# A change to a kernel

A Trainium2 kernel in Tile for eight cores. Each change is traced through the code before it is run; then its result is given, and at the end why.

## The inputs

From the reference program:

~~~python
kernel_name = 'mk_flamingo_gated_d2_seqx_r4_02be8a'
~~~

The reference program's inputs, by name, type and shape, before any split over the cores:

~~~text
x: bfloat16 [4, 512, 256]
ctx_1024: bfloat16 [4, 64, 256]
g_xattn: bfloat16 [2]
g_ffn: bfloat16 [2]
L0_xattn_Wq: bfloat16 [256, 256]
L0_xattn_Wk: bfloat16 [256, 256]
L0_xattn_Wv: bfloat16 [256, 256]
L0_xattn_Wo: bfloat16 [256, 256]
L0_ffn_gate_w: bfloat16 [8, 256]
L0_ffn_W1: bfloat16 [8, 256, 1024]
L0_ffn_b1: bfloat16 [8, 1024]
L0_ffn_W2: bfloat16 [8, 1024, 256]
L0_ffn_b2: bfloat16 [8, 256]
L0_ffn_sW1: bfloat16 [256, 1024]
L0_ffn_sb1: bfloat16 [1024]
L0_ffn_sW2: bfloat16 [1024, 256]
L0_ffn_sb2: bfloat16 [256]
L1_xattn_Wq: bfloat16 [256, 256]
L1_xattn_bq: bfloat16 [256]
L1_xattn_Wk: bfloat16 [256, 256]
L1_xattn_bk: bfloat16 [256]
L1_xattn_Wv: bfloat16 [256, 256]
L1_xattn_bv: bfloat16 [256]
L1_xattn_ln_gamma: bfloat16 [256]
L1_xattn_ln_beta: bfloat16 [256]
L1_ffn_Wr: bfloat16 [256, 8]
L1_ffn_W1: bfloat16 [8, 256, 1024]
L1_ffn_b1: bfloat16 [8, 1024]
L1_ffn_W2: bfloat16 [8, 1024, 256]
L1_ffn_b2: bfloat16 [8, 256]
~~~

## The kernel

This version passes the check below. Parts that the changes do not touch are left out, as marked.

~~~python
import concourse.bass as bass
import concourse.tile as tile
from concourse import mybir
from concourse.replica_groups import get_cc_xor_peer_info
F32 = mybir.dt.float32
BF = mybir.dt.bfloat16
U32 = mybir.dt.uint32
ALU = mybir.AluOpType
ACT = mybir.ActivationFunctionType
AX = mybir.AxisListType
I32 = mybir.dt.int32
PE, AC = mybir.EngineType.PE, mybir.EngineType.Activation
NE = 8
NB = 11
NS = 8
EPS = 1e-5
WARM0 = 16
def input_shard_spec():
    return {
        "x": (("core_a", "core_b"), "hbm", None),
        "ctx_1024": (("core_a", "core_b"), None, None),
    }
def kernel(tc, ins, outs):
# ... lines 24 to 26 left out
    with ExitStack() as st:
        cp = st.enter_context(tc.sbuf_pool(name="const", bufs=1))
        wk = st.enter_context(tc.sbuf_pool(name="work", bufs=2))
        hp = st.enter_context(tc.sbuf_pool(name="hid", bufs=3))
        ps = st.enter_context(tc.psum_pool(name="ps", bufs=1))
        def pst(shape, dt, tag, bufs):
            return ps.tile(shape, dt, name=tag, tag=tag, bufs=bufs)
        ones = cp.tile([128, 256], BF, name="ones")
        nc.vector.memset(ones[:], 1.0)
        def keep_warm(n):
            p = pst([128, 256], F32, "Y", 2)
            for _ in range(n):
                nc.tensor.matmul(p[:], lhsT=ones[:, 0:128], rhs=ones[:], start=True, stop=True)
        keep_warm(WARM0)
        ident = cp.tile([128, 128], BF, name="ident")
# ... lines 42 to 44 left out
        gt = cp.tile([128, 4], BF, name="gt")
        nc.gpsimd.dma_start(out=gt[:, 0:2], in_=ins["g_xattn"][None, :].to_broadcast([128, 2]))
        x_bf = cp.tile([128, 2, 256], BF, name="x_bf")
        ctx_sb = cp.tile([64, 256], BF, name="ctx_sb")
        def loadw(nm, eng):
            t = cp.tile([128, 2, 256], BF, name=nm, tag="wnat", bufs=4)
            eng.dma_start(out=t[:], in_=ins[nm].rearrange("(k p) d -> p k d", p=128))
            return t
# ... lines 53 to 58 left out
        sW = cp.tile([128, 8, 512], BF, name="sW", tag="t8")
# ... lines 60 to 64 left out
        rowsB = cp.tile([128, 128], BF, name="rowsB")
# ... lines 66 to 69 left out
        b1 = [cp.tile([8, 1024], BF, name=f"b1_{l}") for l in range(2)]
        b2 = [cp.tile([9, 256], BF, name=f"b2_{l}") for l in range(2)]
        wall = {}
        def loadall(l, u):
            wall[l, u] = t = cp.tile([128, 8, 2048], BF, name=f"wall_{l}_{u}")
            if u == 1:
                nc.sync.dma_start(out=t[:].rearrange("p e (k f) -> p (e k) f", k=2),
                                  in_=ins[f"L{l}_ffn_W1"].rearrange("e (k p) f -> p (e k) f", p=128))
            else:
                nc.sync.dma_start(out=t[:].rearrange("p e (c d) -> p (e c) d", c=8),
                                  in_=ins[f"L{l}_ffn_W2"].rearrange("e (c p) d -> p (e c) d", p=128))
# ... lines 81 to 89 left out
        bkb = cp.tile([64, 256], BF, name="bkb")
        nc.sync.dma_start(out=bkb[:], in_=ins["L1_xattn_bk"][None, :].to_broadcast([64, 256]))
        bvb = cp.tile([64, 256], BF, name="bvb")
        nc.sync.dma_start(out=bvb[:], in_=ins["L1_xattn_bv"][None, :].to_broadcast([64, 256]))
        gam = cp.tile([128, 256], BF, name="gam")
        nc.sync.dma_start(out=gam[:], in_=ins["L1_xattn_ln_gamma"][None, :].to_broadcast([128, 256]))
        bet = cp.tile([128, 256], BF, name="bet")
        nc.sync.dma_start(out=bet[:], in_=ins["L1_xattn_ln_beta"][None, :].to_broadcast([128, 256]))
        wr = cp.tile([128, 2, 8], BF, name="wr")
# ... lines 99 to 104 left out
        iota8 = cp.tile([128, 8], F32, name="iota8")
        nc.gpsimd.iota(iota8[:], pattern=[[1, 8]], base=0, channel_multiplier=0, allow_small_or_imprecise_dtypes=True)
        iotaP = cp.tile([128, 1], F32, name="iotaP")
        nc.gpsimd.iota(iotaP[:], pattern=[[0, 1]], base=0, channel_multiplier=1, allow_small_or_imprecise_dtypes=True)
        mhalf = cp.tile([128, 2], F32, name="mhalf")
        nc.gpsimd.memset(mhalf[:], -0.5)
        bm16 = cp.tile([128, 8, 16], F32, name="bm16")
        nc.gpsimd.memset(bm16[:], 1.0)
        nc.gpsimd.affine_select(out=bm16[:], in_=bm16[:], pattern=[[-16, 8], [0, 16]], compare_op=ALU.is_ge,
                                fill=0.0, base=0, channel_multiplier=1)
        nc.gpsimd.affine_select(out=bm16[:], in_=bm16[:], pattern=[[16, 8], [0, 16]], compare_op=ALU.is_ge,
                                fill=0.0, base=15, channel_multiplier=-1)
        iota128 = cp.tile([128, 128], BF, name="iota128")
        nc.gpsimd.iota(iota128[:], pattern=[[1, 128]], base=0, channel_multiplier=0, allow_small_or_imprecise_dtypes=True)
        iotaN = cp.tile([128, NB], F32, name="iotaN")
        nc.gpsimd.iota(iotaN[:], pattern=[[-128, NB]], base=2048, channel_multiplier=0, allow_small_or_imprecise_dtypes=True)
        iotaB = cp.tile([128, NB], F32, name="iotaB")
        nc.gpsimd.iota(iotaB[:], pattern=[[1, NB]], base=0, channel_multiplier=0, allow_small_or_imprecise_dtypes=True)
        upper = cp.tile([128, 128], BF, name="upper")
        nc.gpsimd.memset(upper[:], 1.0)
        nc.gpsimd.affine_select(out=upper[:], in_=upper[:], pattern=[[1, 128]], compare_op=ALU.is_gt,
                                fill=0.0, base=0, channel_multiplier=-1)
        DV = mybir.EngineType.DVE
        ordered = tc.manual_schedule(engines={PE, AC, DV})
        ordered.__enter__()
        warm = cp.tile([128, 1], F32, name="warm")
        nc.scalar.activation(warm[:], ones[:, 0:1], ACT.Gelu)
        tg = cp.tile([128, 4], F32, name="tg")
        tgh = cp.tile([128, 1], F32, name="tgh")
        def copy(eng, dst, src):
            (nc.vector.tensor_copy if eng == "v" else nc.scalar.copy)(dst, src)
        def transp(dst, src_list, eng, rows=128):
            n = len(src_list)
            p = pst([128, n, 128], BF, "tp", 2)
            for i, s in enumerate(src_list):
                nc.tensor.transpose(p[:, i, 0:rows], s, ident[0:rows, 0:rows])
            copy(eng, dst, p[:, :, 0:rows])
        def rstd(mv, nm):
            rs = cp.tile([128, 2], F32, name=f"rs_{nm}")
            ve = wk.tile([128, 2], F32, name="ve", tag="ve")
            nc.vector.tensor_scalar(ve[:], mv[:, :, 1], EPS, None, op0=ALU.add)
            nc.gpsimd.tensor_tensor(rs[:], ve[:], mhalf[:], op=ALU.pow)
            return rs
        def ln_stats(srcs, nm):
            mv = wk.tile([128, 2, 2], F32, name="mv", tag="mv")
            st6 = wk.tile([128, 2, 6], F32, name="bst", tag="bst")
            for i in range(2):
                nc.vector.bn_stats(st6[:, i, :], srcs[i])
            for i in range(2):
                nc.vector.bn_aggr(mv[:, i, :], st6[:, i, :])
            return mv, rstd(mv, nm)
        ctxT = cp.tile([128, 2, 64], BF, name="ctxT")
        transp(ctxT[:], [ctx_sb[:, 0:128], ctx_sb[:, 128:256]], "v", rows=64)
        def wT(w, e0, e1):
            t = cp.tile([128, 2, 256], BF, name="wT", tag="wT", bufs=3)
            for k in range(2):
                transp(t[:, k, :].rearrange("p (j o) -> p j o", j=2),
                       [w[:, j, 128 * k:128 * k + 128] for j in range(2)], e0 if k == 0 else e1)
            return t
        at16 = cp.tile([128, 8192], BF, name="at16", tag="t16")
        def proj(wt, tag):
            p = pst([128, 2, 64], F32, tag, 2)
            for j in range(2):
                for k in range(2):
                    nc.tensor.matmul(p[:, j, :], lhsT=wt[:, k, 128 * j:128 * j + 128], rhs=ctxT[:, k, :],
                                     start=(k == 0), stop=(k == 1))
            return p
        kbd, vbd = (at16[:, o:o + 1024].rearrange("p (j h s) -> p j h s", j=2, h=8) for o in (0, 1024))
        KW = at16[:, 2048:4096].rearrange("p (k j f) -> p k j f", k=2, j=2)
        VW = at16[:, 4096:6144].rearrange("p (q d) -> p q d", q=8)
        wk0T = wT(wk0, "v", "s")
        pk = proj(wk0T, "Y")
        mv, rs = ln_stats([x_bf[:, i, :] for i in range(2)], "a0")
# ... lines 178 to 182 left out
        vT = cp.tile([128, 2, 64], F32, name="vT")
# ... lines 184 to 187 left out
        xnk = cp.tile([128, 2, 256], BF, name="xn", tag="xn", bufs=2)
        xnT = cp.tile([128, 2, 256], BF, name="xnT", tag="xnT", bufs=2)
        for i in range(2):
            nc.vector.tensor_scalar(xnk[:, i, :], x_bf[:, i, :], mv[:, i, 0:1], rs[:, i:i + 1],
                                    op0=ALU.subtract, op1=ALU.mult)
        def make_KW(j):
            for k in range(2):
                p = pst([128, 512], F32, "A", 2)
                nc.tensor.matmul(p[:], lhsT=wq0[:, j, 128 * k:128 * k + 128], rhs=kbd[:, j].rearrange("p h s -> p (h s)"),
                                 start=True, stop=True)
                copy("v" if k == 0 else "s", KW[:, k, j, :], p[:])
# ... lines 199 to 204 left out
        vsum = cp.tile([128, 2], F32, name="vsum")
        nc.vector.tensor_reduce(vsum[:], vT[:], axis=AX.X, op=ALU.add)
        vsb = cp.tile([128, 2, 128], BF, name="vsb")
        nc.vector.tensor_copy(vsb[:], vsum[:, :, None].to_broadcast([128, 2, 128]))
        nc.vector.tensor_scalar(tgh[:], tg[:, 0:1], 0.5, None, op0=ALU.mult)
        sgT = cp.tile([128, 8, 256], BF, name="sgT", tag="h4")
        def scores(q):
            p = pst([128, 2, 256], F32, "A", 2)
            for u in range(2):
                pr = 2 * q + u
                j, hh = pr // 4, pr % 4
                for k in range(2):
                    nc.tensor.matmul(p[:, u, :], lhsT=KW[:, k, j, 128 * hh:128 * hh + 128], rhs=xnT[:, k, :],
                                     start=(k == 0), stop=(k == 1))
            nc.scalar.activation(sgT[:, 2 * q:2 * q + 2, :], p[:], ACT.Tanh, scale=0.125)
        def values(q):
            p = pst([128, 2, 256], F32, "Y", 2)
            for u in range(2):
                pr = 2 * q + u
                j, hh = pr // 4, pr % 4
                nc.tensor.matmul(p[:, u, :], lhsT=vbd[:, j].rearrange("p h s -> p (h s)")[:, 128 * hh:128 * hh + 128],
                                 rhs=wo0T[:, j, :], start=True, stop=True)
            nc.vector.tensor_scalar(VW[:, 2 * q:2 * q + 2, :], p[:], tgh[:], None, op0=ALU.mult)
        x1 = cp.tile([128, 2, 256], F32, name="x1", tag="xres", bufs=2)
        ao = [pst([128, 256], F32, "acc", 2) for i in range(2)]
        def attend(q):
            for pr in (2 * q, 2 * q + 1):
                for i in range(2):
                    nc.tensor.matmul(ao[i][:], lhsT=sgT[:, pr, 128 * i:128 * i + 128], rhs=VW[:, pr, :],
                                     start=(pr == 0), stop=(pr == 7))
# ... lines 235 to 246 left out
        xc = cp.tile([128, 2, 256], F32, name="xc", tag="xres", bufs=2)
# ... lines 248 to 250 left out
        bTs = cp.tile([128, 128], F32, name="bTs")
        gateT = cp.tile([128, 2, 8], BF, name="gateT")
        transp(bTs[:, None, :], [rowsB[:]], "s")
        nc.gpsimd.tensor_copy(gateT[:], bTs[:, 10:26].rearrange("p (k e) -> p k e", k=2))
        bqT = cp.tile([128, 2], BF, name="bqT")
# ... lines 256 to 259 left out
        keep_warm(8)
        def x_make0(i):
            nc.vector.tensor_tensor(x1[:, i, :], xc[:, i, :], ao[i][:], op=ALU.add)
        M1 = cp.tile([128, 2, 256], BF, name="M1")
        bqB = cp.tile([128, 256], F32, name="bqB")
        gamt = cp.tile([128, 256], F32, name="gamt")
        x1b = cp.tile([128, 2, 256], F32, name="x1b")
        def l1_context():
            wts = []
            for nm, w in (("wk1T", wk1), ("wv1T", wv1)):
                t = cp.tile([128, 2, 256], BF, name="wT", tag="wT", bufs=3)
                for k in range(2):
                    transp(t[:, k, :].rearrange("p (j o) -> p j o", j=2),
                           [w[:, j, 128 * k:128 * k + 128] for j in range(2)], "v")
                    yield
                wts.append(t)
            kv1 = []
            for nm, wt, bb in (("k1", wts[0], bkb), ("v1", wts[1], bvb)):
                p = pst([64, 256], F32, "tp", 2)
                for k in range(2):
                    nc.tensor.matmul(p[:], lhsT=ctxT[:, k, :], rhs=wt[:, k, :], start=(k == 0), stop=(k == 1))
                t = cp.tile([64, 256], BF, name=nm)
                nc.vector.tensor_tensor(t[:], p[:], bb[:], op=ALU.add)
                kv1.append(t)
                yield
            yield
            kvp = pst([128, 2, 128], F32, "tp", 2)
            for j in range(2):
                nc.tensor.matmul(kvp[:, j, :], lhsT=kv1[0][:, 128 * j:128 * j + 128], rhs=kv1[1][:, 128 * j:128 * j + 128],
                                 start=True, stop=True)
            kvbd = cp.tile([128, 2, 128], BF, name="kvbd")
            for j in range(2):
                nc.vector.scalar_tensor_tensor(kvbd[:, j, :], kvp[:, j, :], 0.25, bm16[:].rearrange("p a b -> p (a b)"),
                                               op0=ALU.mult, op1=ALU.mult)
            yield
            yield
            for k in range(2):
                mp = pst([128, 256], F32, "tp", 2)
                for j in range(2):
                    nc.tensor.matmul(mp[:, 128 * j:128 * j + 128], lhsT=wq1[:, j, 128 * k:128 * k + 128],
                                     rhs=kvbd[:, j, :], start=True, stop=True)
                nc.vector.tensor_copy(M1[:, k, :], mp[:])
                nc.vector.tensor_tensor(M1[:, k, 128 * k:128 * k + 128], mp[:, 128 * k:128 * k + 128], ident[:], op=ALU.add)
                yield
            yield
            cs = pst([128, 256], F32, "tp", 2)
            for k in range(2):
                nc.tensor.matmul(cs[:], lhsT=ones[:, 0:128], rhs=M1[:, k, :], start=(k == 0), stop=(k == 1))
            for k in range(2):
                nc.vector.scalar_tensor_tensor(M1[:, k, :], cs[:], -1.0 / 256, M1[:, k, :], op0=ALU.mult, op1=ALU.add)
            yield
            bqp = pst([128, 2, 128], F32, "tp", 2)
            for j in range(2):
                nc.tensor.matmul(bqp[:, j, :], lhsT=bqT[:, j:j + 1].to_broadcast([128, 128]), rhs=kvbd[:, j, :],
                                 start=True, stop=True)
            nc.vector.tensor_copy(bqB[:], bqp[:].rearrange("p a b -> p (a b)"))
            nc.gpsimd.tensor_scalar(gamt[:], gam[:], tg[:, 1:2], None, op0=ALU.mult)
            bett = cp.tile([128, 256], F32, name="bett")
            nc.gpsimd.tensor_scalar(bett[:], bet[:], tg[:, 1:2], None, op0=ALU.mult)
            for i in range(2):
                nc.gpsimd.tensor_tensor(x1b[:, i, :], x1[:, i, :], bett[:], op=ALU.add)
            yield
        hS = cp.tile([128, 8, 256], BF, name="hS", tag="h4")
        def moe(l, x_in, lag, x_make=None, extra=iter(())):
            xn = cp.tile([128, 2, 256], BF, name="xn", tag="xn", bufs=2)
            xT = cp.tile([128, 2, 256], BF, name="xnT", tag="xnT", bufs=2)
            mv = wk.tile([128, 2, 2], F32, name="mv", tag="mv")
            for i in range(2):
                if x_make is not None:
                    x_make(i)
                st6 = wk.tile([128, 6], F32, name="bst", tag="bst")
                nc.vector.bn_stats(st6[:], x_in[:, i, :])
                nc.vector.bn_aggr(mv[:, i, :], st6[:])
                nc.vector.tensor_scalar(xn[:, i, :], x_in[:, i, :], mv[:, i, 0:1], None, op0=ALU.subtract)
                transp(xT[:, :, 128 * i:128 * i + 128], [xn[:, i, 0:128], xn[:, i, 128:256]], "s")
            rs = rstd(mv, f"f{l}")
            rw = gateT if l == 0 else wr
            nb = 9 if l == 0 else 8
            def ct(shape, nm, dt=F32):
                return cp.tile(shape, dt, name=f"{nm}{l}")
            hAll = cp.tile([128, NS, 8, 128], BF, name="hAll", tag="t16")
            acc = [pst([128, 256], F32, "acc", 2) for i in range(2)]
            def adv(g, n=1):
                for _ in range(n):
                    next(g, None)
            def shared():
                xs = cp.tile([128, 2, 256], BF, name="xs", tag="xnT", bufs=2)
                for i in range(2):
                    dg = wk.tile([128, 128], BF, name="dg", tag="dg")
                    nc.scalar.activation(dg[:], ident[:], ACT.Copy, scale=rs[:, i:i + 1])
                    p = pst([128, 2, 128], F32, "Y", 2)
                    for k in range(2):
                        nc.tensor.matmul(p[:, k, :], lhsT=xn[:, i, 128 * k:128 * k + 128], rhs=dg[:], start=True, stop=True)
                    nc.scalar.copy(xs[:, :, 128 * i:128 * i + 128], p[:])
                yield
                for c2 in range(4):
                    p = pst([128, 2, 256], F32, "Y", 2)
                    for u in range(2):
                        c = 2 * c2 + u
                        for k in range(2):
                            nc.tensor.matmul(p[:, u, :], lhsT=sW1[:, k, 128 * c:128 * c + 128], rhs=xs[:, k, :],
                                             start=(k == 0), stop=(k == 1))
                    for u in range(2):
                        c = 2 * c2 + u
                        nc.scalar.activation(hS[:, c, :], p[:, u, :], ACT.Gelu, bias=bTs[:, c:c + 1])
                    yield
                for c in range(8):
                    for i in range(2):
                        nc.tensor.matmul(acc[i][:], lhsT=hS[:, c, 128 * i:128 * i + 128], rhs=sW2[:, c, :],
                                         start=(c == 0), stop=False)
                    yield
            gs = shared() if l == 0 else iter(())
            lp = pst([128, 2, 8], F32, "tp", 2)
            for i in range(2):
                for k in range(2):
                    nc.tensor.matmul(lp[:, i, :], lhsT=xT[:, k, 128 * i:128 * i + 128], rhs=rw[:, k, :],
                                     start=(k == 0), stop=(k == 1))
            keep_warm(4 if l == 0 else 6)
            mx = ct([128, 2, 8], "mx")
            mi = ct([128, 2, 8], "mi", U32)
            for i in range(2):
                nc.vector.max(mx[:, i, :], lp[:, i, :])
# ... lines 382 to 395 left out
            nc.gpsimd.tensor_tensor(dd[:], mx[:, :, 0:1], mx[:, :, 1:2], op=ALU.subtract)
            nc.gpsimd.tensor_tensor(dd[:, :, 0], dd[:, :, 0], rs[:], op=ALU.mult)
            th = ct([128, 2, 1], "th")
            nc.scalar.activation(th[:], dd[:], ACT.Tanh, scale=0.5)
            ww = ct([128, 2, 2], "ww")
            nc.gpsimd.tensor_scalar(ww[:, :, 0:1], th[:], 0.5, 0.5, op0=ALU.mult, op1=ALU.add)
            nc.gpsimd.tensor_scalar(ww[:, :, 1:2], th[:], -0.5, 0.5, op0=ALU.mult, op1=ALU.add)
            hi = ct([128, 8], "hi")
            nc.vector.tensor_scalar(hi[:], pp[:, 2, :], 128.5, None, op0=ALU.is_gt)
            nbe = ct([128, 8], "nbe")
            nc.vector.scalar_tensor_tensor(nbe[:], pp[:, 2, :], 0.5, hi[:], op0=ALU.is_gt, op1=ALU.add)
            bs9 = ct([128, 9], "bs9")
            nc.gpsimd.memset(bs9[:, 0:1], 0.0)
            nc.vector.tensor_tensor_scan(bs9[:, 1:9], nbe[:], nbe[:], 0.0, op0=ALU.add, op1=ALU.bypass)
            key = ct([128, 2, 8], "key")
            nc.vector.scalar_tensor_tensor(key[:], bs9[:, None, 0:8].to_broadcast([128, 2, 8]), 128.0, pp[:, 0:2, :],
                                           op0=ALU.mult, op1=ALU.add)
            ge = ct([128, NB, 7], "ge")
            nc.vector.tensor_tensor(ge[:], bs9[:, None, 1:8].to_broadcast([128, NB, 7]),
                                    iotaB[:, :, None].to_broadcast([128, NB, 7]), op=ALU.is_le)
            jk = ct([128, 2, 2, 8], "jk")
            nc.vector.tensor_tensor(jk[:], m[:], key[:, :, None, :].to_broadcast([128, 2, 2, 8]), op=ALU.mult)
            eidx = ct([128, NB + 1], "eidx", I32)
            with nc.allow_low_precision("small integer counts"):
                nc.vector.tensor_reduce(eidx[:, 0:NB], ge[:], axis=AX.X, op=ALU.add)
            kk = ct([128, 2, 2], "kk")
            nc.vector.tensor_reduce(kk[:], jk[:], axis=AX.X, op=ALU.add)
            nc.gpsimd.tensor_copy(eidx[:, NB:NB + 1], bs9[:, 8:9])
            oh = ct([8, NB], "oh", BF)
            nc.gpsimd.tensor_scalar(oh[:], eidx[0:8, 0:NB], iotaP[0:8, 0:1], None, op0=ALU.is_equal)
            d = ct([128, 2, 2, NB], "d", I32)
            nc.vector.tensor_tensor(d[:], iotaN[:, None, None, :].to_broadcast([128, 2, 2, NB]),
                                    kk[:, :, :, None].to_broadcast([128, 2, 2, NB]), op=ALU.add)
            nc.vector.tensor_scalar(d[:], d[:], 2047, None, op0=ALU.bitwise_and)
            col = ct([128, 2, NB], "col")
            nc.vector.tensor_tensor(col[:], d[:, :, 0, :], d[:, :, 1, :], op=ALU.min)
            wb = ct([128, 2, 2, NB], "wb")
            nc.gpsimd.tensor_scalar(wb[:], d[:], 127.5, None, op0=ALU.is_lt)
            nc.gpsimd.tensor_tensor(wb[:], wb[:], ww[:, :, :, None].to_broadcast([128, 2, 2, NB]), op=ALU.mult)
            cw = ct([128, 2, NB], "cw")
            nc.gpsimd.tensor_tensor(cw[:], wb[:, :, 0, :], wb[:, :, 1, :], op=ALU.add)
            comb = cp.tile([128, 2, 9], BF, name=f"comb{l}")
            nc.gpsimd.memset(comb[:], 1.0)
            mw = ct([128, 2, 2, 8], "mw")
            nc.gpsimd.tensor_tensor(mw[:], m[:], ww[:, :, :, None].to_broadcast([128, 2, 2, 8]), op=ALU.mult)
            nc.gpsimd.tensor_tensor(comb[:, :, 0:8], mw[:, :, 0, :], mw[:, :, 1, :], op=ALU.add)
            w1f = wall[l, 1][:].rearrange("p e f -> p (e f)")
            w2f = wall[l, 2][:].rearrange("p e f -> p (e f)")
            if l == 0:
                adv(gs, 2)
            else:
                keep_warm(8)
            def load_experts(lo, hi, eng):
                return nc.values_load_multi_w_load_instructions(
                    eidx[0:1, lo:hi], engines=[eng], min_val=0, max_val=7,
                    skip_runtime_bounds_check_because="it counts 7 comparisons, so it is in 0..7")[1]
            ev_pe = load_experts(0, NS, PE)
            nblk = nc.values_load_multi_w_load_instructions(
                eidx[0:1, NB:NB + 1], min_val=0, max_val=NB,
                skip_runtime_bounds_check_because="512 assignments fill at most 11 blocks")[1][0]
            cT = cp.tile([9, 2, 128], BF, name=f"cT{l}")
            def bias_rows():
                cTp = pst([9, 2, 128], BF, "tp", 2)
                for i in range(2):
                    nc.tensor.transpose(cTp[0:nb, i, :], comb[:, i, 0:nb], ident[:])
                nc.vector.tensor_copy(cT[0:nb], cTp[0:nb])
                yield
                for i in range(2):
                    nc.tensor.matmul(acc[i][:], lhsT=cT[0:nb, i, :], rhs=b2[l][0:nb, :], start=(l == 1), stop=False)
                yield
            gb = bias_rows()
            bb = ct([128, 8, NB], "bb")
            def w1_steps(b, epe, hb):
                S = wk.tile([128, 2, 128], BF, name="S", tag="S", bufs=3)
                for i in range(2):
                    nc.vector.tensor_scalar(S[:, i, :], iota128[:], col[:, i, b:b + 1], rs[:, i:i + 1],
                                            op0=ALU.is_equal, op1=ALU.mult)
                yield
                xg = pst([128, 2, 128], F32, "tp", 2)
                for h in range(2):
                    for i in range(2):
                        nc.tensor.matmul(xg[:, h, :], lhsT=xn[:, i, 128 * h:128 * h + 128], rhs=S[:, i, :],
                                         start=(i == 0), stop=(i == 1))
                xgT = wk.tile([128, 2, 128], BF, name="xgT", tag="xgT", bufs=3)
                nc.vector.tensor_copy(xgT[:], xg[:])
                yield
                for c4 in range(2):
                    p = pst([128, 4, 128], F32, "A", 2)
                    for u in range(4):
                        c = 4 * c4 + u
                        for k in range(2):
                            nc.tensor.matmul(p[:, u, :], lhsT=w1f[:, bass.ds(epe * 2048 + (1024 * k + 128 * c), 128)],
                                             rhs=xgT[:, k, :], start=(k == 0), stop=(k == 1))
                        if u == 3:
                            for c in range(4 * c4, 4 * c4 + 4):
                                nc.scalar.activation(hb[:, c, :], p[:, c - 4 * c4, :], ACT.Gelu, bias=bb[:, c, b:b + 1])
                        yield
            def w2_steps(b, epe, hb, stop):
                Sw = wk.tile([128, 2, 128], BF, name="Sw", tag="Sw", bufs=2)
                for i in range(2):
                    nc.vector.tensor_scalar(Sw[:, i, :], iota128[:], col[:, i, b:b + 1], cw[:, i, b:b + 1],
                                            op0=ALU.is_equal, op1=ALU.mult)
                yield
                y = pst([128, 256], F32, "Y", 2)
                for c in range(8):
                    nc.tensor.matmul(y[:], lhsT=hb[:, c, :], rhs=w2f[:, bass.ds(epe * 2048 + 256 * c, 256)],
                                     start=(c == 0), stop=(c == 7))
                    if c == 2:
                        STp = pst([128, 2, 128], BF, "tp", 2)
                        for i in range(2):
                            nc.tensor.transpose(STp[:, i, :], Sw[:, i, :], ident[:])
                        ST = wk.tile([128, 2, 128], BF, name="ST", tag="ST", bufs=2)
                        nc.vector.tensor_copy(ST[:], STp[:])
                    yield
                ysb = wk.tile([128, 256], BF, name="ysb", tag="ysb", bufs=2)
                nc.vector.tensor_copy(ysb[:], y[:])
                yield
                for i in range(2):
                    nc.tensor.matmul(acc[i][:], lhsT=ST[:, i, :], rhs=ysb[:], start=False, stop=stop)
                yield
            g1 = [w1_steps(b, ev_pe[b], hAll[:, b]) for b in range(NS)]
            g2 = [w2_steps(b, ev_pe[b], hAll[:, b], b == NS - 1) for b in range(NS)]
            adv(g1[0], 2)
            bbp = pst([128, 8, NB], F32, "tp", 2)
            for c in range(8):
                nc.tensor.matmul(bbp[:, c, :], lhsT=b1[l][:, 128 * c:128 * c + 128], rhs=oh[:], start=True, stop=True)
            nc.scalar.copy(bb[:], bbp[:])
            adv(g1[1])
            for t in range(NS + lag + 1):
                b2i = t - lag
                if b2i == 0:
                    adv(g2[0])
                for c in range(8):
                    if t < NS:
                        adv(g1[t])
                        adv(gs)
                    if c == 3 and t + 1 < NS:
                        adv(g1[t + 1])
                    if 0 <= b2i < NS:
                        adv(g2[b2i])
                    if c == 5 and t + 2 < NS:
                        adv(g1[t + 2])
                    if c == 5 and 0 <= b2i + 1 < NS and b2i >= 0:
                        adv(g2[b2i + 1])
                    if c == 4 and 0 <= b2i - 1 < NS:
                        adv(g2[b2i - 1])
                    if b2i >= 1 and c % 2 == 1:
                        adv(extra)
                if 0 <= b2i < NS:
                    adv(g2[b2i])
                if t < 2:
                    adv(gb)
            adv(extra, 100)
            with tc.If(nblk > NS):
                e_pe = load_experts(NS, NB, PE)
                for b in range(NS, NB):
                    for _ in w1_steps(b, e_pe[b - NS], hAll[:, b - NS]):
                        pass
                    for _ in w2_steps(b, e_pe[b - NS], hAll[:, b - NS], b == NB - 1):
                        pass
            return acc
        acc = moe(0, x1, lag=4, x_make=x_make0, extra=l1_context())
        every = cp.tile([128, 8, 512], BF, name="every", tag="t8")
        nc.gpsimd.memset(every[:], 0.0)
        x2h = cp.tile([128, 2, 256], BF, name="x2h", tag="xn", bufs=2)
        x2t = cp.tile([128, 2, 256], F32, name="x2t")
        x2b = cp.tile([128, 2, 256], F32, name="x2b", tag="xres", bufs=2)
        xT1 = cp.tile([128, 2, 256], BF, name="xnT", tag="xnT", bufs=2)
        pa = pst([128, 2, 256], F32, "A", 2)
        chain = tc.manual_schedule(engines={mybir.EngineType.Pool})
        chain.__enter__()
        for i in range(2):
            nc.vector.scalar_tensor_tensor(x2h[:, i, :], acc[i][:], tg[:, 2:3], x1[:, i, :], op0=ALU.mult, op1=ALU.add)
        for i in range(2):
            transp(xT1[:, :, 128 * i:128 * i + 128], [x2h[:, i, 0:128], x2h[:, i, 128:256]], "s")
        for i in range(2):
            for k in range(2):
                nc.tensor.matmul(pa[:, i, :], lhsT=xT1[:, k, 128 * i:128 * i + 128], rhs=M1[:, k, :],
                                 start=(k == 0), stop=(k == 1))
        keep_warm(30)
        mv, rs1 = ln_stats([x2h[:, i, :] for i in range(2)], "a1")
        for i in range(2):
            nc.scalar.activation(x2t[:, i, :], acc[i][:], ACT.Copy, scale=tg[:, 2:3])
            nc.gpsimd.tensor_tensor(x2b[:, i, :], x2t[:, i, :], x1b[:, i, :], op=ALU.add)
        w = [wk.tile([128, 256], F32, name="w", tag="w") for i in range(2)]
        for i in range(2):
            nc.vector.scalar_tensor_tensor(w[i][:], pa[:, i, :], rs1[:, i:i + 1], bqB[:], op0=ALU.mult, op1=ALU.add)
        mv, rs2 = ln_stats([w[i][:] for i in range(2)], "b1")
        x3 = cp.tile([128, 2, 256], F32, name="x3", tag="xres", bufs=2)
        for i in range(2):
            nc.vector.scalar_tensor_tensor(w[i][:], w[i][:], mv[:, i, 0:1], gamt[:], op0=ALU.subtract, op1=ALU.mult)
        def x_make1(i):
            nc.vector.scalar_tensor_tensor(x3[:, i, :], w[i][:], rs2[:, i:i + 1], x2b[:, i, :], op0=ALU.mult, op1=ALU.add)
        chain.__exit__(None, None, None)
        acc = moe(1, x3, lag=2, x_make=x_make1)
        mine = cp.tile([128, 2, 256], BF, name="mine", tag="xnT", bufs=2)
# ... lines 592 to 606 left out
        ov = out.rearrange("b (h i p) d -> p (b h) i d", h=2, p=128)
        nc.sync.dma_start(out=ov[:, 0], in_=mine[:])
        for q, (lo, hi) in enumerate(((1, 3), (3, 5), (5, 8))):
# ... lines 610 to 612 left out
~~~

## The check

Each version is built for the chip and then run in the instruction-level simulator with its race detector on. The run must end, and the outputs must be finite and agree with the reference within bounds. A version can fail by a data race, a semaphore race, a deadlock, NaN or inf, wrong values, a read of memory that it has not written, or a refusal by the build. The simulator fills memory that was never written with NaN and refuses most reads of bytes that still belong to an earlier tile. Tile gives a tile its slot at its first write; tiles of one tag take their slots in the order in which the code first writes them, while other ready work may be reordered; a deadlock over slots is found when the kernel is built. The race detector takes semaphore waits and drains, with what follows from them, as order. Queue order serves between TensorE's matmuls and transposes, except in the row-tile case below; on another engine it does not order a compute instruction's write after an earlier compute instruction's read, whatever the distance. It also counts as data races, when nothing orders them, two engines on one PSUM bank and 32-partition quadrant, reads included; two matmuls from different row tiles of one tiling mode into one bank and quadrant; and two Pool instructions in which different Q7 cores both read or both write the same 16 partitions, the cores being counted from each operand's start partition. A wait on an engine's compute instruction covers its earlier compute instructions. Most reads of SBUF or PSUM bytes last written under another tensor's name are refused, padding included.

## Change 1, to the kernel above

~~~diff
--- before.py
+++ after.py
@@ -11,8 +11,8 @@
 I32 = mybir.dt.int32
 PE, AC = mybir.EngineType.PE, mybir.EngineType.Activation
 NE = 8
-NB = 11
-NS = 8
+RING = 4
+MINC = 40
 EPS = 1e-5
 WARM0 = 16
 def input_shard_spec():
@@ -114,12 +114,8 @@
                                 fill=0.0, base=0, channel_multiplier=1)
         nc.gpsimd.affine_select(out=bm16[:], in_=bm16[:], pattern=[[16, 8], [0, 16]], compare_op=ALU.is_ge,
                                 fill=0.0, base=15, channel_multiplier=-1)
-        iota128 = cp.tile([128, 128], BF, name="iota128")
-        nc.gpsimd.iota(iota128[:], pattern=[[1, 128]], base=0, channel_multiplier=0, allow_small_or_imprecise_dtypes=True)
-        iotaN = cp.tile([128, NB], F32, name="iotaN")
-        nc.gpsimd.iota(iotaN[:], pattern=[[-128, NB]], base=2048, channel_multiplier=0, allow_small_or_imprecise_dtypes=True)
-        iotaB = cp.tile([128, NB], F32, name="iotaB")
-        nc.gpsimd.iota(iotaB[:], pattern=[[1, NB]], base=0, channel_multiplier=0, allow_small_or_imprecise_dtypes=True)
+        iota1 = cp.tile([128, 256], BF, name="iota1")
+        nc.gpsimd.iota(iota1[:], pattern=[[1, 256]], base=1, channel_multiplier=0, allow_small_or_imprecise_dtypes=True)
         upper = cp.tile([128, 128], BF, name="upper")
         nc.gpsimd.memset(upper[:], 1.0)
         nc.gpsimd.affine_select(out=upper[:], in_=upper[:], pattern=[[1, 128]], compare_op=ALU.is_gt,
@@ -314,7 +310,7 @@
                                  start=True, stop=True)
             nc.vector.tensor_copy(bqB[:], bqp[:].rearrange("p a b -> p (a b)"))
             nc.gpsimd.tensor_scalar(gamt[:], gam[:], tg[:, 1:2], None, op0=ALU.mult)
-            bett = cp.tile([128, 256], F32, name="bett")
+            bett = cp.tile([128, 256], F32, name="bett", tag="wnat", bufs=4)
             nc.gpsimd.tensor_scalar(bett[:], bet[:], tg[:, 1:2], None, op0=ALU.mult)
             for i in range(2):
                 nc.gpsimd.tensor_tensor(x1b[:, i, :], x1[:, i, :], bett[:], op=ALU.add)
@@ -337,7 +333,7 @@
             nb = 9 if l == 0 else 8
             def ct(shape, nm, dt=F32):
                 return cp.tile(shape, dt, name=f"{nm}{l}")
-            hAll = cp.tile([128, NS, 8, 128], BF, name="hAll", tag="t16")
+            hAll = cp.tile([128, RING, 8, 256], BF, name="hAll", tag="t16")
             acc = [pst([128, 256], F32, "acc", 2) for i in range(2)]
             def adv(g, n=1):
                 for _ in range(n):
@@ -369,6 +365,11 @@
                                          start=(c == 0), stop=False)
                     yield
             gs = shared() if l == 0 else iter(())
+            bb = ct([128, 8, 8], "bb")
+            bbp = pst([128, 8, 8], F32, "Y", 2)
+            for c in range(8):
+                nc.tensor.matmul(bbp[:, c, :], lhsT=b1[l][:, 128 * c:128 * c + 128], rhs=ident[0:8, 0:8], start=True, stop=True)
+            nc.scalar.copy(bb[:], bbp[:])
             lp = pst([128, 2, 8], F32, "tp", 2)
             for i in range(2):
                 for k in range(2):
@@ -400,40 +401,15 @@
             ww = ct([128, 2, 2], "ww")
             nc.gpsimd.tensor_scalar(ww[:, :, 0:1], th[:], 0.5, 0.5, op0=ALU.mult, op1=ALU.add)
             nc.gpsimd.tensor_scalar(ww[:, :, 1:2], th[:], -0.5, 0.5, op0=ALU.mult, op1=ALU.add)
-            hi = ct([128, 8], "hi")
-            nc.vector.tensor_scalar(hi[:], pp[:, 2, :], 128.5, None, op0=ALU.is_gt)
-            nbe = ct([128, 8], "nbe")
-            nc.vector.scalar_tensor_tensor(nbe[:], pp[:, 2, :], 0.5, hi[:], op0=ALU.is_gt, op1=ALU.add)
-            bs9 = ct([128, 9], "bs9")
-            nc.gpsimd.memset(bs9[:, 0:1], 0.0)
-            nc.vector.tensor_tensor_scan(bs9[:, 1:9], nbe[:], nbe[:], 0.0, op0=ALU.add, op1=ALU.bypass)
-            key = ct([128, 2, 8], "key")
-            nc.vector.scalar_tensor_tensor(key[:], bs9[:, None, 0:8].to_broadcast([128, 2, 8]), 128.0, pp[:, 0:2, :],
-                                           op0=ALU.mult, op1=ALU.add)
-            ge = ct([128, NB, 7], "ge")
-            nc.vector.tensor_tensor(ge[:], bs9[:, None, 1:8].to_broadcast([128, NB, 7]),
-                                    iotaB[:, :, None].to_broadcast([128, NB, 7]), op=ALU.is_le)
-            jk = ct([128, 2, 2, 8], "jk")
-            nc.vector.tensor_tensor(jk[:], m[:], key[:, :, None, :].to_broadcast([128, 2, 2, 8]), op=ALU.mult)
-            eidx = ct([128, NB + 1], "eidx", I32)
-            with nc.allow_low_precision("small integer counts"):
-                nc.vector.tensor_reduce(eidx[:, 0:NB], ge[:], axis=AX.X, op=ALU.add)
-            kk = ct([128, 2, 2], "kk")
-            nc.vector.tensor_reduce(kk[:], jk[:], axis=AX.X, op=ALU.add)
-            nc.gpsimd.tensor_copy(eidx[:, NB:NB + 1], bs9[:, 8:9])
-            oh = ct([8, NB], "oh", BF)
-            nc.gpsimd.tensor_scalar(oh[:], eidx[0:8, 0:NB], iotaP[0:8, 0:1], None, op0=ALU.is_equal)
-            d = ct([128, 2, 2, NB], "d", I32)
-            nc.vector.tensor_tensor(d[:], iotaN[:, None, None, :].to_broadcast([128, 2, 2, NB]),
-                                    kk[:, :, :, None].to_broadcast([128, 2, 2, NB]), op=ALU.add)
-            nc.vector.tensor_scalar(d[:], d[:], 2047, None, op0=ALU.bitwise_and)
-            col = ct([128, 2, NB], "col")
-            nc.vector.tensor_tensor(col[:], d[:, :, 0, :], d[:, :, 1, :], op=ALU.min)
-            wb = ct([128, 2, 2, NB], "wb")
-            nc.gpsimd.tensor_scalar(wb[:], d[:], 127.5, None, op0=ALU.is_lt)
-            nc.gpsimd.tensor_tensor(wb[:], wb[:], ww[:, :, :, None].to_broadcast([128, 2, 2, NB]), op=ALU.mult)
-            cw = ct([128, 2, NB], "cw")
-            nc.gpsimd.tensor_tensor(cw[:], wb[:, :, 0, :], wb[:, :, 1, :], op=ALU.add)
+            pos1 = ct([128, 2, 8], "pos1")
+            nc.vector.scalar_tensor_tensor(pos1[:], pp[:, 0:2, :], 1.0, msum[:], op0=ALU.add, op1=ALU.mult)
+            cnt = ct([128, 8], "cnt")
+            cols = ct([128, 8], "cols", I32)
+            nc.vector.tensor_scalar(cols[:], pp[:, 2, :], float(MINC), None, op0=ALU.max)
+            nc.vector.tensor_copy(cnt[:], pp[:, 2, :])
+            off9 = ct([128, 9], "off9")
+            nc.gpsimd.memset(off9[:, 0:1], 0.0)
+            offi = ct([128, 8], "offi", I32)
             comb = cp.tile([128, 2, 9], BF, name=f"comb{l}")
             nc.gpsimd.memset(comb[:], 1.0)
             mw = ct([128, 2, 2, 8], "mw")
@@ -445,14 +421,30 @@
                 adv(gs, 2)
             else:
                 keep_warm(8)
-            def load_experts(lo, hi, eng):
+            def load(src, engines, lo, hi):
                 return nc.values_load_multi_w_load_instructions(
-                    eidx[0:1, lo:hi], engines=[eng], min_val=0, max_val=7,
-                    skip_runtime_bounds_check_because="it counts 7 comparisons, so it is in 0..7")[1]
-            ev_pe = load_experts(0, NS, PE)
-            nblk = nc.values_load_multi_w_load_instructions(
-                eidx[0:1, NB:NB + 1], min_val=0, max_val=NB,
-                skip_runtime_bounds_check_because="512 assignments fill at most 11 blocks")[1][0]
+                    src, engines=engines, min_val=lo, max_val=hi,
+                    skip_runtime_bounds_check_because="counts and running counts of at most 256 and 512 choices")[1]
+            def one_hot(e, marked=True):
+                S = wk.tile([128, 2, 256], BF, name="S", tag="S", bufs=2)
+                for i in range(2):
+                    o, a = S[:, i, :], iota1[:]
+                    if marked:
+                        o, a = o.shape_from_register(dv1[e]), a.shape_from_register(dv1[e])
+                    nc.vector.tensor_scalar(o, a, pos1[:, i, e:e + 1], rs[:, i:i + 1], op0=ALU.is_equal, op1=ALU.mult)
+                return S
+            pe1 = [nc.tensor.shape_register(e) for e in range(8)]
+            ac1 = [nc.scalar.shape_register(e) for e in range(8)]
+            dv1 = [nc.vector.shape_register(e) for e in range(8)]
+            dv2 = [nc.vector.shape_register(8 + e) for e in range(8)]
+            S0 = one_hot(0, marked=False)
+            nv = load(cols[0:1, 0:8], [PE, AC, DV], MINC, 256)
+            for e in (0, 4):
+                r4 = range(e, e + 4)
+                nc.tensor.move_shape(pe1[e:e + 4], [[(1, nv[x])] for x in r4])
+                nc.scalar.move_shape(ac1[e:e + 4], [[(1, nv[x])] for x in r4])
+                nc.vector.move_shape(dv2[e:e + 4], [[(1, nv[x]), (256, 2)] for x in r4])
+                nc.vector.move_shape(dv1[e:e + 4], [[(1, nv[x])] for x in r4])
             cT = cp.tile([9, 2, 128], BF, name=f"cT{l}")
             def bias_rows():
                 cTp = pst([9, 2, 128], BF, "tp", 2)
@@ -464,101 +456,114 @@
                     nc.tensor.matmul(acc[i][:], lhsT=cT[0:nb, i, :], rhs=b2[l][0:nb, :], start=(l == 1), stop=False)
                 yield
             gb = bias_rows()
-            bb = ct([128, 8, NB], "bb")
-            def w1_steps(b, epe, hb):
-                S = wk.tile([128, 2, 128], BF, name="S", tag="S", bufs=3)
-                for i in range(2):
-                    nc.vector.tensor_scalar(S[:, i, :], iota128[:], col[:, i, b:b + 1], rs[:, i:i + 1],
-                                            op0=ALU.is_equal, op1=ALU.mult)
-                yield
-                xg = pst([128, 2, 128], F32, "tp", 2)
+            yc = cp.tile([128, 2, 768], BF, name=f"yc{l}", tag="yc")
+            ST = cp.tile([128, 4, 256], BF, name=f"ST{l}", tag="ST")
+            ov = []
+            def scatter_weights():
+                nc.vector.tensor_tensor_scan(off9[:, 1:9], cnt[:], cnt[:], 0.0, op0=ALU.add, op1=ALU.bypass)
+                nc.vector.tensor_copy(offi[:], off9[:, 0:8])
+                key = ct([128, 2, 8], "key")
+                nc.vector.tensor_tensor(key[:], pos1[:], off9[:, None, 0:8].to_broadcast([128, 2, 8]), op=ALU.add)
+                jk = ct([128, 2, 2, 8], "jk")
+                nc.vector.tensor_tensor(jk[:], m[:], key[:, :, None, :].to_broadcast([128, 2, 2, 8]), op=ALU.mult)
+                kk = ct([128, 2, 2, 2], "kk")
+                nc.vector.tensor_reduce(kk[:, 0], jk[:], axis=AX.X, op=ALU.add)
+                nc.vector.tensor_scalar(kk[:, 1], kk[:, 0], -256.0, None, op0=ALU.add)
+                ov.extend(load(offi[0:1, 0:8], [DV], 0, 512))
+                yield
+                for hf in range(2):
+                    Sw = wk.tile([128, 2, 256], BF, name="Sw", tag="Sw", bufs=1)
+                    for i in range(2):
+                        t1 = wk.tile([128, 256], BF, name="swt", tag="swt", bufs=1)
+                        for k, o in ((0, Sw[:, i, :]), (1, t1[:])):
+                            nc.vector.tensor_scalar(o, iota1[:], kk[:, hf, i, k:k + 1], ww[:, i, k:k + 1],
+                                                    op0=ALU.is_equal, op1=ALU.mult)
+                        nc.vector.tensor_tensor(Sw[:, i, :], Sw[:, i, :], t1[:], op=ALU.add)
+                        yield
+                    for u in range(2):
+                        STp = pst([128, 2, 128], BF, "tp", 2)
+                        for i in range(2):
+                            nc.tensor.transpose(STp[:, i, :], Sw[:, i, 128 * u:128 * u + 128], ident[:])
+                        nc.vector.tensor_copy(ST[:, 2 * hf + u, :], STp[:].rearrange("p i t -> p (i t)"))
+                        yield
+            gw = scatter_weights()
+            def w1_steps(e):
+                hb = hAll[:, e % RING]
+                S = S0 if e == 0 else one_hot(e)
+                yield
+                xg = pst([128, 2, 256], F32, "tp", 2)
                 for h in range(2):
                     for i in range(2):
-                        nc.tensor.matmul(xg[:, h, :], lhsT=xn[:, i, 128 * h:128 * h + 128], rhs=S[:, i, :],
-                                         start=(i == 0), stop=(i == 1))
-                xgT = wk.tile([128, 2, 128], BF, name="xgT", tag="xgT", bufs=3)
-                nc.vector.tensor_copy(xgT[:], xg[:])
-                yield
-                for c4 in range(2):
-                    p = pst([128, 4, 128], F32, "A", 2)
-                    for u in range(4):
-                        c = 4 * c4 + u
+                        nc.tensor.matmul(xg[:, h, :].shape_from_register(pe1[e]), lhsT=xn[:, i, 128 * h:128 * h + 128],
+                                         rhs=S[:, i, :].shape_from_register(pe1[e]), start=(i == 0), stop=(i == 1))
+                xgT = wk.tile([128, 2, 256], BF, name="xgT", tag="xgT", bufs=2)
+                nc.vector.tensor_copy(xgT[:].shape_from_register(dv2[e]), xg[:].shape_from_register(dv2[e]))
+                yield
+                for c2 in range(4):
+                    p = pst([128, 2, 256], F32, "A", 2)
+                    for u in range(2):
+                        c = 2 * c2 + u
                         for k in range(2):
-                            nc.tensor.matmul(p[:, u, :], lhsT=w1f[:, bass.ds(epe * 2048 + (1024 * k + 128 * c), 128)],
-                                             rhs=xgT[:, k, :], start=(k == 0), stop=(k == 1))
-                        if u == 3:
-                            for c in range(4 * c4, 4 * c4 + 4):
-                                nc.scalar.activation(hb[:, c, :], p[:, c - 4 * c4, :], ACT.Gelu, bias=bb[:, c, b:b + 1])
-                        yield
-            def w2_steps(b, epe, hb, stop):
-                Sw = wk.tile([128, 2, 128], BF, name="Sw", tag="Sw", bufs=2)
-                for i in range(2):
-                    nc.vector.tensor_scalar(Sw[:, i, :], iota128[:], col[:, i, b:b + 1], cw[:, i, b:b + 1],
-                                            op0=ALU.is_equal, op1=ALU.mult)
-                yield
-                y = pst([128, 256], F32, "Y", 2)
-                for c in range(8):
-                    nc.tensor.matmul(y[:], lhsT=hb[:, c, :], rhs=w2f[:, bass.ds(epe * 2048 + 256 * c, 256)],
-                                     start=(c == 0), stop=(c == 7))
-                    if c == 2:
-                        STp = pst([128, 2, 128], BF, "tp", 2)
-                        for i in range(2):
-                            nc.tensor.transpose(STp[:, i, :], Sw[:, i, :], ident[:])
-                        ST = wk.tile([128, 2, 128], BF, name="ST", tag="ST", bufs=2)
-                        nc.vector.tensor_copy(ST[:], STp[:])
+                            nc.tensor.matmul(p[:, u, :].shape_from_register(pe1[e]),
+                                             lhsT=w1f[:, 2048 * e + 1024 * k + 128 * c:2048 * e + 1024 * k + 128 * c + 128],
+                                             rhs=xgT[:, k, :].shape_from_register(pe1[e]), start=(k == 0), stop=(k == 1))
+                    for u in range(2):
+                        c = 2 * c2 + u
+                        nc.scalar.activation(hb[:, c, :].shape_from_register(ac1[e]), p[:, u, :].shape_from_register(ac1[e]),
+                                             ACT.Gelu, bias=bb[:, c, e:e + 1])
                     yield
-                ysb = wk.tile([128, 256], BF, name="ysb", tag="ysb", bufs=2)
-                nc.vector.tensor_copy(ysb[:], y[:])
-                yield
-                for i in range(2):
-                    nc.tensor.matmul(acc[i][:], lhsT=ST[:, i, :], rhs=ysb[:], start=False, stop=stop)
-                yield
-            g1 = [w1_steps(b, ev_pe[b], hAll[:, b]) for b in range(NS)]
-            g2 = [w2_steps(b, ev_pe[b], hAll[:, b], b == NS - 1) for b in range(NS)]
+            def w2_steps(e):
+                hb = hAll[:, e % RING]
+                y = pst([128, 2, 256], F32, "Y", 2)
+                for h in range(2):
+                    for c in range(8):
+                        o = 2048 * e + 256 * c + 128 * h
+                        nc.tensor.matmul(y[:, h, :].shape_from_register(pe1[e]), lhsT=w2f[:, o:o + 128],
+                                         rhs=hb[:, c, :].shape_from_register(pe1[e]), start=(c == 0), stop=(c == 7))
+                        if c % 2:
+                            yield
+                nc.vector.tensor_copy(yc[:, :, bass.ds(ov[e], 256)], y[:])
+                yield
+            g1 = [w1_steps(e) for e in range(8)]
+            g2 = [w2_steps(e) for e in range(8)]
             adv(g1[0], 2)
-            bbp = pst([128, 8, NB], F32, "tp", 2)
-            for c in range(8):
-                nc.tensor.matmul(bbp[:, c, :], lhsT=b1[l][:, 128 * c:128 * c + 128], rhs=oh[:], start=True, stop=True)
-            nc.scalar.copy(bb[:], bbp[:])
             adv(g1[1])
-            for t in range(NS + lag + 1):
+            for t in range(8 + lag):
                 b2i = t - lag
-                if b2i == 0:
-                    adv(g2[0])
-                for c in range(8):
-                    if t < NS:
+                for q in range(4):
+                    if t < 8:
                         adv(g1[t])
                         adv(gs)
-                    if c == 3 and t + 1 < NS:
+                    if q == 1 and t + 1 < 8:
                         adv(g1[t + 1])
-                    if 0 <= b2i < NS:
-                        adv(g2[b2i])
-                    if c == 5 and t + 2 < NS:
+                    if 0 <= b2i < 8:
+                        adv(g2[b2i], 2)
+                    if q == 2 and t + 2 < 8:
                         adv(g1[t + 2])
-                    if c == 5 and 0 <= b2i + 1 < NS and b2i >= 0:
-                        adv(g2[b2i + 1])
-                    if c == 4 and 0 <= b2i - 1 < NS:
-                        adv(g2[b2i - 1])
-                    if b2i >= 1 and c % 2 == 1:
+                    if t >= 1:
+                        adv(gw)
+                    if b2i >= 1:
                         adv(extra)
-                if 0 <= b2i < NS:
+                if 0 <= b2i < 8:
                     adv(g2[b2i])
                 if t < 2:
                     adv(gb)
+                adv(gs, 2)
             adv(extra, 100)
-            with tc.If(nblk > NS):
-                e_pe = load_experts(NS, NB, PE)
-                for b in range(NS, NB):
-                    for _ in w1_steps(b, e_pe[b - NS], hAll[:, b - NS]):
-                        pass
-                    for _ in w2_steps(b, e_pe[b - NS], hAll[:, b - NS], b == NB - 1):
-                        pass
+            for j in range(4):
+                yt = pst([128, 256], BF, "tp", 2)
+                for h in range(2):
+                    nc.tensor.transpose(yt[:, 128 * h:128 * h + 128], yc[:, h, 128 * j:128 * j + 128], ident[:])
+                ysb = wk.tile([128, 256], BF, name="ysb", tag="ysb", bufs=2)
+                copy("v" if j % 2 == 0 else "s", ysb[:], yt[:])
+                for i in range(2):
+                    nc.tensor.matmul(acc[i][:], lhsT=ST[:, j, 128 * i:128 * i + 128], rhs=ysb[:], start=False, stop=(j == 3))
             return acc
-        acc = moe(0, x1, lag=4, x_make=x_make0, extra=l1_context())
+        acc = moe(0, x1, lag=3, x_make=x_make0, extra=l1_context())
         every = cp.tile([128, 8, 512], BF, name="every", tag="t8")
         nc.gpsimd.memset(every[:], 0.0)
         x2h = cp.tile([128, 2, 256], BF, name="x2h", tag="xn", bufs=2)
-        x2t = cp.tile([128, 2, 256], F32, name="x2t")
+        x2t = cp.tile([128, 2, 256], F32, name="x2t", tag="h4")
         x2b = cp.tile([128, 2, 256], F32, name="x2b", tag="xres", bufs=2)
         xT1 = cp.tile([128, 2, 256], BF, name="xnT", tag="xnT", bufs=2)
         pa = pst([128, 2, 256], F32, "A", 2)
@@ -577,7 +582,7 @@
         for i in range(2):
             nc.scalar.activation(x2t[:, i, :], acc[i][:], ACT.Copy, scale=tg[:, 2:3])
             nc.gpsimd.tensor_tensor(x2b[:, i, :], x2t[:, i, :], x1b[:, i, :], op=ALU.add)
-        w = [wk.tile([128, 256], F32, name="w", tag="w") for i in range(2)]
+        w = [cp.tile([128, 256], F32, name="w", tag="wT", bufs=3) for i in range(2)]
         for i in range(2):
             nc.vector.scalar_tensor_tensor(w[i][:], pa[:, i, :], rs1[:, i:i + 1], bqB[:], op0=ALU.mult, op1=ALU.add)
         mv, rs2 = ln_stats([w[i][:] for i in range(2)], "b1")
~~~

### Trace

1. The hunks, in order.
   - Constants: `NB`, `NS` give way to `RING = 4`, `MINC = 40`.
   - `iota128`, `iotaN`, `iotaB` go; `iota1` [128,256] BF holds 1..256.
   - `bett` joins tag `wnat` (4 slots).
   - `hAll` becomes [128,4,8,256] in tag `t16`.
   - `bb`/`bbp` move ahead of the router; `bbp` uses tag `Y`.
   - Block arithmetic is replaced by `pos1`, `cnt`, `cols`, `off9`, `offi`.
   - `load`, `one_hot` and shape registers on PE, ScalarE and VectorE are added.
   - `yc` [128,2,768], `ST` [128,4,256] and `scatter_weights` are added.
   - `w1_steps`/`w2_steps` run per expert with register-given column counts. The `tc.If` block goes and a tail of transposes, copies and matmuls into `acc` is added.
   - Lag 4 becomes 3; `x2t` joins `h4`, `w` joins `wT`.

2. Constants and iota. Does bf16 hold 256? Yes, it has 8 significant bits, so 1..256 are exact. `pos1 = (pp + 1) * msum` is 0 for an unchosen token and otherwise 1..256, so a one-hot row matches at most one column. `msum`, `m` and `pp` come from lines left out. The removed names appear in no printed line after the change.

3. Retagged tiles. `bett` is 256 x 4 = 1024 bytes per partition, as is a `wnat` tile (2 x 256 x 2). By its first write, `l1_context` has issued its reads of `wk1`, `wv1` and `wq1`, so slots can come free. `w` is 1024 bytes, the size of a `wT` tile, whose last readers are the k1/v1 matmuls. `x2t` takes 2048 bytes of the 4096-byte `h4` slot, after `hS`'s last matmuls. None of these waits on something later.

4. `hAll`. Size: 4 x 8 x 256 x 2 = 16384 bytes, equal to `at16`'s 8192 x 2. Does w1 for expert 4 overwrite a ring entry too early? With lag 3, w2(0) runs at t=3 (`b2i = 0`): four trips of `adv(g2[b2i], 2)` make its 8 matmul steps, and the closing `adv` makes the copy. w1(4) writes ring entry 0 at t=4, after w2(0) in program order, and Tile draws the write-after-read wait. With lag 2 there is one more stage to spare.

5. Generator counts. `w1_steps` has 6 yields: S, xg, four c2 steps. g1[0] gets 2 before the loop and 4 at t=0. g1[1] gets 1, then 1 at t=0 q=1, then 4 at t=1. g1[7] gets 1 at t=5 q=2, 1 at t=6 q=1 and 4 at t=7. All reach their last Gelu. S has 2 buffers: S for expert 2 is first written at t=0 q=2, after xg(0) and after xg(1) was issued at q=1, so no slot cycle arises.

6. `gs` and `gb`. `adv(gs, 2)` gives xs and c2=0; t=0 gives c2=1,2,3 and c=0, which starts `acc`; two more give c=1,2. At t=1 c=3..6 follow, then the bias matmul with `start=(l == 1)`, then c=7. For l=0 the bank is started before the bias is added; for l=1 the bias starts it. The tail sets `stop=(j == 3)`.

7. `gw`. First advance at t=1 q=0, which fills `ov`. The first use, `bass.ds(ov[e], 256)`, is at the end of t=3 (lag 3) or t=2 (lag 2), later in program order. Nine yields: 4 at t=1, 4 at t=2, 1 at t=3, so all four ST entries exist before the tail. `ov` is at most 512, and 512 + 256 = 768 fits `yc`.

8. PSUM banks. `xg` is 2 x 256 x 4 = 2048 bytes, one bank; so are `p` and `y`. Two groups share a bank with `start=True` in turn: does the second destroy the first? The first has finished, and the Trainium skill's PSUM page says the start flag clears bits over the bank and not data, so the first half keeps its sums. Readers come after both groups and Tile serializes same-bank engines.

9. Register-shaped accesses. S: `one_hot` writes nv[e] columns, and the matmul reads nv[e] of them through `pe1[e]`. S0 is written in full. `xg` is written for nv columns in each half, and the copy reads `dv2[e]` = [(1,nv),(256,2)], the same columns. `p`, `hb` and the Gelu likewise agree. Whether the builder accepts these registers is not shown; the verdict cannot rest on it.

10. `y`. The matmul writes `y[:, h, :].shape_from_register(pe1[e])`, so only columns 0..nv[e]-1 of each 256-column half. Then comes `nc.vector.tensor_copy(yc[:, :, bass.ds(ov[e], 256)], y[:])`: no shape register, 512 fp32 words per partition. Is nv[e] 256? `cols = max(count, 40)`, and 512 choices over 8 experts average 64. With nv = 64, columns 64..255 and 320..511 are read without this `y` having written them.

11. Does anything write those columns under this `y`? No memset of it appears; the only writers are those 16 matmuls. The slot is one of two under tag `Y`, which earlier held `bbp`, `keep_warm` and `shared` tiles. The start flag clears bits only, so the old bytes stay and belong to those tiles. All share the name string "Y", yet each `pst` call makes a separate tile.

12. Would the surplus spoil the values? Copies go in order e=0..7 and each next offset is `ov[e]` + count, so surplus columns are overwritten, and those past 512 are never transposed. The final sums would be right on stale finite bytes. The fault is the read itself, which the check refuses.

13. Tail: `yc` columns 0..511 are all covered, since the counts sum to 512. `ysb` and `yt` are fully written. The new `yc`, `ST` and S sizes add several KiB; the total cannot be formed from the printed lines.

14. Weighing. The full read of `y` happens in layer 0 at the first w2, on every schedule, for any expert with fewer than 256 choices. The orders and slots traced otherwise hold. The forecast is a refused read of stale bytes at the first `yc` copy; the remaining doubt is whether the simulator counts the register-shaped matmul as covering the whole tile.

Verdict before the run: it reads memory that it has not written, or goes out of bounds (chance of passing: 20 in 100).

### Result

The version read memory that it had not written, or went out of bounds.

~~~text
concourse.bass_interp.WorkerFailure: Worker process crashed during simulation: 1 (exit code 1), 2 (exit code 1), 3 (exit code 1), 4 (exit code 1), 5 (exit code 1), 6 (exit code 1), 7 (exit code 1), 8 (exit code 1)
Worker 1 raised RuntimeError: Attempt to read data for psum tensor Y_780 (id: 65) accessed memory that's potentially conflicting with
- Y_581 (line 33, id: 45)
(The other workers' errors are in this exception's `raised`, and on stderr.)
~~~

## Trying a fix

Steps 10 and 11 found it: reader `Y_780` (id 65) is `y`, and `Y_581` (id 45, line 33) is an earlier tile of tag `Y`. A repair can define the columns past nv[e]; clearing `y` does so without joining the `bass.ds` offset to a shape register.

~~~diff
--- before.py
+++ after.py
@@ -516,4 +516,5 @@
                 hb = hAll[:, e % RING]
                 y = pst([128, 2, 256], F32, "Y", 2)
+                nc.vector.memset(y[:], 0.0)
                 for h in range(2):
                     for c in range(8):
~~~

The memset writes all 512 words of each `y` under its own name, and the first matmul of each half still overwrites its nv[e] columns, so the copy carries sums and zeros. Surplus zeros are overwritten by the next expert or lie past column 512. The slot's earlier readers precede the memset in code order, so no cycle over tag `Y` is expected. A second fault behind the first, in the tail or the retagged tiles, is the main risk. Chance of passing: 77 in 100.

The patched version passed the check.

The run confirms that giving every word of `y` a write under its own name ends the refused read, and the check finds no second fault; the patched version was not run on a chip. The patch cures the unwritten read, but the copy stays 512 words wide. Each expert's first `y` matmul now waits for a memset. Another place is the copy, narrowed half by half with `dv1[e]`, untested beside `bass.ds`.

## Why change 1 failed

The deciding rule comes from the check and the message: most reads of bytes last written under another tile are refused, and the start flag clears bits, not data (PSUM page). Before the change `y` was [128, 256], and matmuls over `y[:]` wrote all of it before `nc.vector.tensor_copy(ysb[:], y[:])` read it. After the change they write nv[e] columns of each half, and the copy still reads all 256.

The surplus columns in `yc` are overwritten by the next expert or lie past 512, so on a chip finite leftovers would not reach the result (not run).

The trace in hindsight. The forecast before the run was right. Step 10 decided it, with step 11 finding no other writer. Step 9's matching widths for S, `xg`, `p` and `hb` stand, and so do step 7's nine yields: 1 + 2 x (2 + 2) = 9. The result settles step 14's doubt: the matmul did not count as covering the tile. Step 13's space sum and the left-out `msum`, `m`, `pp` stayed unproved there; the failing version did build, and the patched version passed with them unchanged.

To carry over. When the writes of a tile are narrowed, by a shape register or otherwise, compare every later read of that tile with the narrowed width, and look for a write of the remaining columns under that same tile.
